# A change to a kernel

A Trainium2 kernel in raw Bass. Each change is traced through the code before it is run; then its result is given, and at the end why.

## The inputs

From the reference program:

~~~python
kernel_name = 'mk_cond_seq_d2_seqx_r8_9f6b7b'
~~~

The reference program's inputs, by name, type and shape:

~~~text
x: float32 [128, 32, 128]
cond_1024: float32 [128, 128]
L0_cond_Wqkv: float32 [128, 384]
L0_cond_bqkv: float32 [384]
L0_cond_Wproj: float32 [128, 128]
L0_cond_bproj: float32 [128]
L0_cond_W1: float32 [128, 512]
L0_cond_b1: float32 [512]
L0_cond_W2: float32 [512, 128]
L0_cond_b2: float32 [128]
L0_cond_Wt: float32 [128, 768]
L0_cond_bt: float32 [768]
L0_cond_g1: float32 [128]
L0_cond_be1: float32 [128]
L0_cond_g2: float32 [128]
L0_cond_be2: float32 [128]
L1_cond_norm1_w: float32 [128]
L1_cond_film1_w: float32 [128, 256]
L1_cond_film1_b: float32 [256]
L1_cond_q_w: float32 [128, 128]
L1_cond_q_b: float32 [128]
L1_cond_k_w: float32 [128, 128]
L1_cond_k_b: float32 [128]
L1_cond_v_w: float32 [128, 128]
L1_cond_v_b: float32 [128]
L1_cond_proj_w: float32 [128, 128]
L1_cond_proj_b: float32 [128]
L1_cond_norm2_w: float32 [128]
L1_cond_film2_w: float32 [128, 256]
L1_cond_film2_b: float32 [256]
L1_cond_mlp_w1: float32 [128, 512]
L1_cond_mlp_b1: float32 [512]
L1_cond_mlp_w2: float32 [512, 128]
L1_cond_mlp_b2: float32 [128]
~~~

## The kernel

This version passes the check below. Parts that the changes do not touch are left out, as marked.

~~~python
from contextlib import ExitStack
import concourse.bass as bass
from concourse import mybir
F32 = mybir.dt.float32
ALU = mybir.AluOpType
ACT = mybir.ActivationFunctionType
AX_X = mybir.AxisListType.X
P = 128
D = 128
NB = 128
L = 32
H, HD = 16, 8
FF = 512
NC = FF // P
TB = P // L
NT = NB * L // P
TG = 4
NG = NT // TG
GB = TG * TB
GN = TG * P
HQ = 4
VW = HD + 1
OW = H * VW
SCALE0 = HD ** -0.5
# ... lines 25 to 28 left out
W_AT, W_ALL = {}, 0
# ... lines 30 to 34 left out
C_AT, C_ALL = {}, 0
# ... lines 36 to 39 left out
def build(nc, x, cond, weights, columns, rows, out):
    with ExitStack() as ctx:
        def sb(name, shape):
            return ctx.enter_context(nc.sbuf_tensor(name, shape, F32))
        def sem(name):
            return ctx.enter_context(nc.semaphore(name))
        gates_d = nc.dram_tensor("gates_scratch", [NB, 2 * D], F32, kind="Internal").ap()
        values_d = nc.dram_tensor("values_scratch", [2, GN, OW], F32, kind="Internal").ap()
        X = sb("X", [P, NT, D])
# ... lines 49 to 57 left out
        vT, wvp, bcol = sb("vT", [D, D]), sb("wvp", [D, D]), sb("bcol", [D, 2, D])
        q_bias, k_bias, r_sums, r_mask = sb("q_bias", [D, 1]), sb("k_bias", [D, HQ]), sb("r_sums", [D, H]), sb("r_mask", [D, HQ])
# ... lines 60 to 62 left out
        stats, mv = sb("stats", [P, TG, 6]), sb("mv", [P, TG, 2])
        v_sb, mk, rstd, shift = (sb(n, [P, 2, TG]) for n in ("v_sb", "mk", "rstd", "shift"))
# ... lines 65 to 68 left out
        Vs = sb("Vs", [P, 2, TG * OW])
        Qx = sb("Qx", [P, 2, GB, HQ, L])
        Kx = sb("Kx", [P, 2, HQ, GN])
        Vx = sb("Vx", [P, 2, GB, HQ, HQ * VW])
# ... lines 73 to 77 left out
        xg, yG, gb = sb("xg", [P, 2, GN]), sb("yG", [P, GN]), sb("gb", [P, GN])
        max1, nmax1 = sb("max1", [P, TG]), sb("nmax1", [P, 2, TG])
        den1, rden1 = sb("den1", [P, 2, TG]), sb("rden1", [P, TG])
        gT = Qx[:, :, :, :, :].rearrange("p v (n b) a t -> p v n (b a t)", n=NC)
        bank = [ctx.enter_context(nc.psum_tensor(f"bank{i}", [P, 512], F32)) for i in range(8)]
        hT_ps, y_ps = bank[0], bank[1]
        x_in = [sem(f"x_in{i}") for i in range(5)]
        cond_in, col_in, row_in, wt_in, wrest_in, wmlp_in = (sem(n) for n in ("cond_in", "col_in", "row_in", "wt_in", "wrest_in", "wmlp_in"))
        consts_ready, zeros_ready = sem("consts_ready"), sem("zeros_ready")
        exp_c, dve_pre, bias_ready = sem("exp_c"), sem("dve_pre"), sem("bias_ready")
        condT_ready, ct_ready = sem("condT_ready"), sem("ct_ready")
        film_ready, gate_ready, ab_ready = sem("film_ready"), sem("gate_ready"), sem("ab_ready")
        gates_stored = sem("gates_stored")
        gates_in = [sem(f"gates_in{i}") for i in range(3)]
        fold_ready, fold_copied, rows_ready = sem("fold_ready"), sem("fold_copied"), sem("rows_ready")
        stats_done, mv_done, v_ready, rstd_ready = sem("stats_done"), sem("mv_done"), sem("v_ready"), sem("rstd_ready")
        pool_chain, dve_chain = sem("pool_chain"), sem("dve_chain")
        xhat_ready, hT_ready, hA_ready, h_ready = (
            sem(n) for n in ("xhat_ready", "hT_ready", "hA_ready", "h_ready"))
# ... lines 97 to 102 stand in the diff
        s_copied = sem("s_copied")
        s_ready, smax_ready, st_ready, pt_ready, pv_done = (
            sem(n) for n in ("s_ready", "smax_ready", "st_ready", "pt_ready", "pv_done"))
        s_used = [sem(f"s_used{i}") for i in range(2)]
        rden_ready, o_used, ot_ready, ot_moved = (sem(n) for n in ("rden_ready", "o_used", "ot_ready", "ot_moved"))
        qkv1_ready, qkv1_moved, s1_ready, s1_masked, max1_ready, sm1_ready, p1_ready, p1T_ready, p1T_moved, rden1_ready = (
            sem(n) for n in ("qkv1_ready", "qkv1_moved", "s1_ready", "s1_masked", "max1_ready", "sm1_ready", "p1_ready", "p1T_ready",
                             "p1T_moved", "rden1_ready"))
        u_ready, g_ready = sem("u_ready"), sem("g_ready")
        out_done = sem("out_done")
        def w(name, i=0, n=D):
            at = W_AT[name][0] + i * n
            return W[:, at:at + n]
        def c(name, i=0):
            at = C_AT[name][0] + i
            return col[:, at:at + 1]
        def r(name):
            return row[:, R_NAMES.index(name), :]
        def by_tile(ap):
            return ap.rearrange("p (t d) -> p t d", t=TG)
        def by_seq(ap):
            return ap.rearrange("p (b t) -> p b t", t=L)
        def wait(eng, s, n):
            if not isinstance(n, int) or n > 0:
                eng.wait_ge(s, n)
        def group_steps(eng, step, first=1, turns=3):
            for g in range(first):
                step(g, g % 2)
            with eng.Fori(0, turns) as i:
                step(i * 2 + first, first % 2)
                step(i * 2 + first + 1, (first + 1) % 2)
            for g in range(first + 2 * turns, NG):
                step(g, g % 2)
        def known(g, low, high):
            return not isinstance(g, int) or low <= g < high
        def x_group(gg):
            if isinstance(gg, int):
                g = gg % NG
                return slice(g * TG, (g + 1) * TG)
            return bass.ds(((gg) % NG) * TG, TG)
# ... lines 143 to 154 left out
        def _(sp):
            xv = x.rearrange("(i p) d -> p i d", p=P)
            ov = out.rearrange("(i p) d -> p i d", p=P)
            sp.dma_start(c_tok[:, :], cond).then_inc(cond_in, 16)
            sp.dma_start(X[:, 0:TG, :], xv[:, 0:TG, :]).then_inc(x_in[0], 16)
            lo, hi = W_AT["Wt"][0], W_AT["Wproj"][0]
# ... lines 161 to 164 left out
            def spread_q(g, p):
                wait(sp, s_ready, 4 * g - 4)
                sp.wait_ge(qkv_moved, 2 * g + 1)
                for a in range(HQ):
                    sp.dma_start(Qx[L * a:L * (a + 1), p, :, a, :], by_seq(Qs[L * a:L * (a + 1), p, :])).then_inc(q_spread[p], 16)
            def spread_v(g, p, k):
                sp.wait_ge(qkv_moved, 2 * g + 2)
                wait(sp, pv_done, 4 * g - 4)
                sp.dma_start(values_d[p].rearrange("(t x) w -> x t w", x=P),
                             Vs[:, p, :].rearrange("p (t w) -> p t w", t=TG)).then_inc(v_stored[p], 16)
                sp.wait_ge(v_stored[p], 16 * (k + 1))
# ... lines 176 to 187 stand in the diff
            def spread_gates(n, i, tiles):
                for b in range(TB):
                    sp.dma_start(gate[L * b:L * (b + 1), tiles, D * i:D * (i + 1)],
                                 src[b:b + 1, tiles, D * i:D * (i + 1)].broadcast_to([L, tiles.stop - tiles.start, D])).then_inc(gates_in[n], 16)
            spread_gates(0, 0, slice(0, NT // 2))
# ... lines 193 to 195 left out
            with sp.Fori(0, 2) as i:
                spread_v(i * 2 + 2, 0, i + 1)
                spread_q(i * 2 + 3, 1)
                spread_v(i * 2 + 3, 1, i + 1)
                spread_q(i * 2 + 4, 0)
            spread_v(6, 0, 3)
# ... lines 202 to 211 stand in the diff
            pool.memset(minus_half[:, :], -0.5).then_inc(pool_chain, 1)
            pool.wait_ge(pool_chain, 1)
            pool.affine_select(out=ident[:, :], in_=ident[:, :], compare_op=ALU.not_equal, fill=1.0, base=0,
                               pattern=[[-1, P]], channel_multiplier=1).then_inc(consts_ready, 1)
            def power(gg, p):
                pool.wait_ge(v_ready, gg + 1)
                wait(pool, xhat_ready, gg - 1)
                pool.tensor_tensor(rstd[:, p, :], v_sb[:, p, :], minus_half[:, :], ALU.pow).then_inc(pool_chain, 1)
                pool.wait_ge(pool_chain, gg + 2)
                pool.tensor_tensor(shift[:, p, :], mk[:, p, :], rstd[:, p, :], ALU.mult).then_inc(rstd_ready, 1)
            def add_shift(gg, p, phase=0, g=-1):
                pool.wait_ge(hA_ready, gg + 1)
                if phase == 0:
                    wait(pool, qkv_ready, 3 * (g + 1))
                elif phase == 2:
                    pool.wait_ge(qkv1_ready, 3 * (g + 1))
                else:
                    pool.wait_ge(u_ready, NC * ((phase // 2) * NG + g + 1))
                pool.tensor_tensor(by_seq(h[:, p, :]), by_seq(hA[:, p, :]),
                                   B[:, seqs(gg)].unsqueeze(2).broadcast_to([P, GB, L]), ALU.add).then_inc(h_ready, 1)
            def subtract_max(g, t):
                tile = 4 * g + t
                pool.wait_ge(smax_ready, tile + 1)
                pool.tensor_tensor(by_seq(Ss[:, 1, :]), by_seq(Sc[:, :]),
                                   smax[:, 1, :].unsqueeze(2).broadcast_to([P, TB * HQ, L]),
                                   ALU.subtract).then_inc(s_used[1], 1)
            def keep(phase, g, p):
# ... lines 239 to 241 left out
                if phase < 2:
                    wait(pool, xg_ready, gg)
                    pool.tensor_tensor(by_tile(gb[:, :]), gate[:, x_group(g), D * phase:D * (phase + 1)], bias,
                                       ALU.mult).then_inc(gb_ready, 1)
                    pool.wait_ge(gb_ready, gg + 1)
                    pool.tensor_tensor(by_tile(xg[:, p, :]), by_tile(gb[:, :]), X[:, x_group(g), :],
                                       ALU.add).then_inc(xg_ready, 1)
                else:
                    pool.tensor_tensor(by_tile(xg[:, p, :]), X[:, x_group(g), :], bias, ALU.add).then_inc(xg_ready, 1)
            def add_gated(phase, g, p):
                gg = phase * NG + g
                pool.wait_ge(y_used, gg + 2)
                at = x_group(g) if isinstance(g, int) else bass.ds((gg + NG) % NG * TG, TG)
# ... lines 255 to 264 stand in the diff
            pool.memset(yG[:, :], 0.0).then_inc(x_updated, 1)
            subtract_max(0, 1)
# ... lines 267 to 273 stand in the diff
                power(g + 3, 1 - p)
                first = isinstance(g, int) and g == 0
                if not first:
                    add_gated(0, g - 1, 1 - p)
                if known(g, 0, NG - 1):
                    subtract_max(g + 1, 1)
                if first:
                    for i in range(5):
                        pool.wait_ge(x_in[i], 16)
                    pool.wait_ge(gates_in[0], 16 * TB)
                    pool.wait_ge(rows_ready, 1)
                    keep(0, g, p)
            def scale_rows(gg, p):
# ... lines 287 to 291 left out
                at = x_group(gg % NG) if isinstance(gg, int) else bass.ds(gg % NG * TG, TG)
                pool.tensor_tensor(by_tile(xhat[:, p, :]), X[:, at, :],
                                   rstd[:, p, :].unsqueeze(2).broadcast_to([P, TG, D]), ALU.mult).then_inc(xhat_ready, 1)
            def attention1(g, p):
                power(2 * NG + g + 3, 1 - p)
                scale_rows(2 * NG + g + 3, 1 - p)
                if isinstance(g, int) and g == 0:
                    add_gated(1, 7, 1)
                keep(2, g, p)
                add_shift(2 * NG + g + 2, p, 2, g)
            def mlp(phase):
# ... lines 303 to 316 stand in the diff
            group_steps(pool, attention0)
            group_steps(pool, mlp(1))
            group_steps(pool, attention1)
            group_steps(pool, mlp(3), turns=2)
        @block.vector
        def _(dve):
# ... lines 323 to 339 left out
            link(dve.tensor_reduce(r_sums[:, :], ident[:, :].rearrange("p (n d) -> p n d", d=HD), AX_X, ALU.add))
            link(dve.tensor_reduce(r_mask[:, :], r_sums[:, :].rearrange("p (a r) -> p r a", a=HQ), AX_X, ALU.add))
            def row_stats(gg, tiles=range(TG)):
                for t in tiles:
# ... lines 344 to 355 stand in the diff
                dve.wait_ge(dve_chain, gg + 1)
                dve.scalar_tensor_tensor(out=v_sb[:, p, :], in0=sqm[:, :], scalar=kind[:, 2, one(gg)], in1=mv[:, :, 1],
                                         op0=ALU.add, op1=ALU.add).then_inc(v_ready, 1)
            def modulate(gg, p, stats_of=None):
                if stats_of is not None:
                    dve.wait_ge(stats_done, stats_of + 1)
                dve.wait_ge(hT_ready, gg + 1)
# ... lines 363 to 369 stand in the diff
                    dve.reciprocal(rden1[:, :], den1[:, p, :]).then_inc(rden1_ready, 1)
                    dve.wait_ge(rden1_ready, g + 1)
                dve.wait_ge(y_ready, gg + 1)
                if phase < 2:
                    dve.wait_ge(x_updated, gg + 1)
                    dve.tensor_tensor(by_tile(yG[:, :]), by_tile(y_ps[:, :]), gate[:, x_group(g), D * phase:D * (phase + 1)],
                                      ALU.mult).then_inc(y_used, 1)
                elif phase == 2:
                    dve.wait_ge(xg_ready, gg + 1)
                    for t in range(TG):
                        last = dve.scalar_tensor_tensor(
                            out=X[:, x_tile(g, t), :], in0=y_ps[:, P * t:P * (t + 1)], scalar=rden1[:, t:t + 1],
                            in1=xg[:, p, P * t:P * (t + 1)], op0=ALU.mult, op1=ALU.add)
# ... lines 383 to 389 stand in the diff
                    dve.wait_ge(s_ready, 4 * g + t + 1)
                    S = bank[4]
                else:
                    dve.wait_ge(s_copied, 2 * g + t // 2 + 1)
                    S = Sc
                dve.tensor_reduce(smax[:, t % 2, :], by_seq(S[:, :]), AX_X, ALU.max).then_inc(smax_ready, 1)
            def subtract_max(g, t):
                dve.wait_ge(smax_ready, 4 * g + t + 1)
                dve.tensor_tensor(by_seq(Ss[:, 0, :]), by_seq(bank[4][:, :]),
                                  smax[:, 0, :].unsqueeze(2).broadcast_to([P, TB * HQ, L]),
                                  ALU.subtract).then_inc(s_used[0], 1)
            def turn(g, t):
                dve.wait_ge(s_used[t % 2], 2 * g + t // 2 + 1)
                wait(dve, pt_ready, 4 * g + t - 1)
                dve.transpose(St[:, t % 2, :], Ss[:, t % 2, :]).then_inc(st_ready, 1)
            def o_bank(half):
                return bank[6 + half][:, 0:2 * OW].rearrange("p (n w) -> p n w", w=VW)
            def invert_sums(g, half):
                dve.wait_ge(pv_done, 4 * g + 2 * half + 2)
# ... lines 409 to 416 stand in the diff
            def softmax1(g, p, stats_of=None):
                dve.wait_ge(s1_ready, g + 1)
                dve.tensor_tensor(by_tile(Ss[:, p, :]), by_tile(bank[7][:, :]),
                                  mask[:, :].unsqueeze(1).broadcast_to([P, TG, P]), ALU.add).then_inc(s1_masked, 1)
                if stats_of is not None:
                    row_stats(stats_of, (0, 1))
                dve.wait_ge(s1_masked, g + 1)
                dve.tensor_reduce(max1[:, :], by_tile(Ss[:, p, :]), AX_X, ALU.max).then_inc(max1_ready, 1)
                if stats_of is not None:
                    row_stats(stats_of, (2, 3))
                    dve.wait_ge(stats_done, stats_of + 1)
                dve.wait_ge(max1_ready, g + 1)
                dve.tensor_scalar(nmax1[:, p, :], max1[:, :], -SCALE1, None, ALU.mult).then_inc(sm1_ready, 1)
            def first_stats(gg):
# ... lines 431 to 437 stand in the diff
            dve.wait_ge(exp_c, 1)
            link(dve.tensor_scalar(sT[:, :], eT[:, :], 1.0, None, ALU.add))
            link(dve.reciprocal(eT[:, :], sT[:, :]))
            dve.tensor_tensor(sT[:, :], cT[:, :], eT[:, :], ALU.mult).then_inc(y_used, 1)
# ... lines 442 to 447 left out
            def film0(phase, g_, be, sh):
                dve.wait_ge(film_ready, phase + 1)
                at = slice(phase * NB, (phase + 1) * NB)
                scale_ps = bank[6][:, (2 * phase + 1) * NB:(2 * phase + 2) * NB]
                shift_ps = bank[6][:, 2 * phase * NB:(2 * phase + 1) * NB]
                link(dve.tensor_scalar(t_mul[:, :], scale_ps, one_plus[:, phase:phase + 1], c(be), ALU.add, ALU.mult))
                dve.tensor_scalar(A[:, at], scale_ps, one_plus[:, phase:phase + 1], c(g_), ALU.add, ALU.mult)
                dve.scalar_tensor_tensor(out=B[:, at], in0=shift_ps, scalar=c("bt", sh), in1=t_mul[:, :],
                                         op0=ALU.add, op1=ALU.add).then_inc(ab_ready, 1)
            film0(0, "g1", "be1", 0)
            dve.tensor_scalar(k_bias[:, :], r_mask[:, :], c("bk"), None, ALU.mult).then_inc(bias_ready, 1)
# ... lines 459 to 465 stand in the diff
            dve.tensor_tensor(gate_b[:, D:2 * D], bank[4][:, D:2 * D], r("gate1"), ALU.add).then_inc(gate_ready, 1)
            film0(1, "g2", "be2", 3)
            dve.tensor_copy(bcol[:, 0, :], c("bv").broadcast_to([D, D]))
# ... lines 469 to 476 stand in the diff
                scale_ps = bank[7][:, (2 * phase - 4) * NB:(2 * phase - 3) * NB]
                shift_ps = bank[7][:, (2 * phase - 3) * NB:(2 * phase - 2) * NB]
# ... lines 479 to 491 stand in the diff
            def attention0(g, p):
                first = isinstance(g, int) and g == 0
                modulate(g + 2, p)
                if not first:
                    invert_sums(g - 1, 1)
                turn(g, 1)
                row_max(g, 2)
# ... lines 499 to 510 stand in the diff
                    row_max(g + 1, 0)
                normalise(g, p, 0)
# ... lines 513 to 519 stand in the diff
                    turn(g + 1, 0)
                    row_max(g + 1, 1)
                if first:
                    dve.wait_ge(gates_in[0], 16 * TB)
            def mlp(phase):
                def step(g, p):
# ... lines 526 to 546 stand in the diff
                if known(g, 1, NG):
                    softmax1(g - 1, 1 - p, 2 * NG + g + 3)
                else:
                    row_stats(2 * NG + g + 3)
                    dve.wait_ge(stats_done, 2 * NG + g + 4)
                aggregate(2 * NG + g + 3, 1 - p)
                if isinstance(g, int) and g == 0:
                    update(1, 7, 1)
                if known(g, 2, NG):
                    update(2, g - 2, p)
                modulate(2 * NG + g + 2, p)
            group_steps(dve, attention0)
# ... lines 559 to 565 stand in the diff
            lo, hi = W_AT["Wproj"][0], W_AT["W1_0"][0]
            act.dma_start(W[:, lo:hi], weights[:, lo:hi]).then_inc(wrest_in, 16)
# ... lines 568 to 572 left out
            def apply(gg, p):
                act.wait_ge(rstd_ready, gg + 1)
                if isinstance(gg, int) and gg == 3 * NG + 3:
                    act.wait_ge(hT_ready, gg)
                else:
                    wait(act, hT_ready, gg - 1)
                for t in range(TG):
                    last = act.activation(xhat[:, p, P * t:P * (t + 1)], X[:, x_tile(gg, t), :], ACT.Identity,
                                          bias=shift[:, p, t:t + 1], scale=rstd[:, p, t:t + 1])
                last.then_inc(xhat_ready, 1)
            def move_q(g, p, k):
                act.wait_ge(qkv_ready, 3 * g + 1)
                wait(act, q_spread[p], 16 * HQ * k)
                act.activation(Qs[:, p, :], bank[2][:, :], ACT.Identity, bias=q_bias[:, :], scale=SCALE0).then_inc(qkv_moved, 1)
# ... lines 587 to 593 left out
            def move_v(g, p, k):
                act.wait_ge(qkv_ready, 3 * g + 3)
                wait(act, v_stored[p], 16 * k)
                vs = Vs[:, p, :].rearrange("p (n w) -> p n w", w=VW)
                act.activation(vs[:, :, 0:HD], bank[2][:, :].rearrange("p (n d) -> p n d", d=HD),
                               ACT.Copy).then_inc(qkv_moved, 1)
            def exps(g, t):
                tile = 4 * g + t
                act.wait_ge(st_ready, tile + 1)
                wait(act, pv_done, tile - 3)
                act.activation(PT[:, t, :], St[:, t % 2, :], ACT.Exp).then_inc(pt_ready, 1)
            def copy_scores(g, t):
                act.wait_ge(s_ready, 4 * g + t + 1)
                wait(act, s_used[1], 2 * g + t // 2)
                act.activation(Sc[:, :], bank[5][:, :], ACT.Copy).then_inc(s_copied, 1)
# ... lines 609 to 627 stand in the diff
            move_q(1, 1, 0)
            def attention0(g, p, k):
                first = isinstance(g, int) and g == 0
# ... lines 631 to 651 stand in the diff
                attention0(i * 2 + 2, 0, i + 1)
            for g in range(5, NG):
                attention0(g, g % 2, g // 2)
            def mlp(phase):
                def step(g, p):
                    m_layer[0] = phase // 2
                    m = (phase // 2) * NG + g
                    first = isinstance(g, int) and g == 0
# ... lines 660 to 668 stand in the diff
            def exps1(g, p):
                act.wait_ge(sm1_ready, g + 1)
                act.wait_ge(x_updated, 2 * NG + g)
# ... lines 672 to 674 left out
                last.then_inc(p1_ready, 1)
            def move_p1(g, p):
                act.wait_ge(p1T_ready, g + 1)
                act.activation(PT[:, p, :], bank[6][:, :], ACT.Copy).then_inc(p1T_moved, 1)
            def move_qkv1(g, p, which):
                act.wait_ge(qkv1_ready, 3 * g + which + 1)
                if which == 0:
                    act.activation(Qs[:, p, :], bank[2][:, :], ACT.Identity, bias=c("q1b")).then_inc(qkv1_moved, 1)
                elif which == 1:
                    act.activation(Kx[:, p, 0, :], bank[3][:, :], ACT.Identity, bias=c("k1b")).then_inc(qkv1_moved, 1)
                else:
# ... lines 686 to 695 stand in the diff
            group_steps(act, mlp(1))
            group_steps(act, attention1, first=2)
            group_steps(act, mlp(3), turns=2)
        @block.tensor
        def _(pe):
# ... lines 701 to 723 left out
            def up(phase, g, p, chunks=range(NC)):
                m = (phase // 2) * NG + g
                pe.wait_ge(h_ready, phase * NG + g + 1)
                for n in chunks:
                    wait(pe, g_ready, NC * (m - 1) + n + 1)
                    last = pe.matmul(bank[2 + n][:, :], w(f"W1_{phase // 2}", n), h[:, p, :], start=True, stop=True)
                    last.then_inc(u_ready, 1)
# ... lines 731 to 737 left out
            def values0(g, p):
                pe.wait_ge(qkv_moved, 2 * g + 1)
                for t in range(TG):
                    last = pe.matmul(bank[2][:, P * t:P * (t + 1)], h[:, p, P * t:P * (t + 1)], w("Wqkv", 2),
                                     start=True, stop=True)
                last.then_inc(qkv_ready, 1)
            def scores0(g, p, t):
# ... lines 745 to 749 left out
                for b in range(TB):
                    at = P * t + L * b
# ... lines 752 to 754 left out
            def weigh0(g, p, t):
# ... lines 756 to 759 left out
                for q in range(HQ):
                    for b in range(TB):
                        at = (t % 2) * OW + q * HQ * VW
# ... lines 763 to 766 left out
            def output_T(g, p):
# ... lines 768 to 771 left out
                last.then_inc(ot_ready, 1)
            def project0(g, p):
                pe.wait_ge(ot_moved, g + 1)
                for t in range(TG):
                    last = pe.matmul(y_ps[:, P * t:P * (t + 1)], OTs[:, p, P * t:P * (t + 1)], w("Wproj"),
# ... lines 777 to 785 stand in the diff
            last.then_inc(film_ready, 1)
            pe.wait_ge(fold_copied, 1)
# ... lines 788 to 794 stand in the diff
            pe.wait_ge(rows_ready, 1)
            scores0(0, 0, 1)
            def attention0(g, p, k):
                first = isinstance(g, int) and g == 0
                rows_T(g + 2, p)
# ... lines 800 to 805 stand in the diff
                if known(g, 0, NG - 1):
                    values0(g + 1, 1 - p)
                if not first:
# ... lines 809 to 822 stand in the diff
                    scores0(g + 1, 1 - p, 1)
                if known(g, 0, NG - 2):
# ... lines 825 to 828 left out
            with pe.Fori(0, 2) as i:
                attention0(i * 2 + 1, 1, i)
# ... lines 831 to 846 stand in the diff
                pe.wait_ge(h_ready, 2 * NG + g + 1)
                wait(pe, qkv1_moved, 3 * g)
                pe.matmul(bank[2][:, :], w("q1"), h[:, p, :], start=True, stop=True).then_inc(qkv1_ready, 1)
                pe.matmul(bank[3][:, :], w("k1"), h[:, p, :], start=True, stop=True).then_inc(qkv1_ready, 1)
                for t in range(TG):
                    last = pe.matmul(bank[4][:, P * t:P * (t + 1)], h[:, p, P * t:P * (t + 1)], wvp[:, :],
                                     start=True, stop=True)
                last.then_inc(qkv1_ready, 1)
            def scores1(g, p):
                pe.wait_ge(qkv1_moved, 3 * g + 2)
                wait(pe, s1_masked, g)
                for t in range(TG):
                    at = slice(P * t, P * (t + 1))
                    last = pe.matmul(bank[7][:, at], Qs[:, p, at], Kx[:, p, 0, at], start=True, stop=True)
                last.then_inc(s1_ready, 1)
# ... lines 862 to 866 left out
            def values1(g, p):
                pe.wait_ge(p1T_moved, g + 1)
                pe.wait_ge(x_updated, 2 * NG + g + 1)
                for t in range(TG):
                    at = slice(P * t, P * (t + 1))
                    last = pe.matmul(y_ps[:, at], PT[:, p, at], Vs[:, p, at], start=True, stop=True)
                last.then_inc(y_ready, 1)
            def mlp(phase):
                def step(g, p):
                    gg = phase * NG + g
                    first = isinstance(g, int) and g == 0
                    if first and phase == 3:
                        values1(6, 0)
                    if first and phase == 1:
                        output_T(7, 1)
                    elif first:
# ... lines 883 to 916 stand in the diff
           L1_cond_v_w, L1_cond_v_b, L1_cond_proj_w, L1_cond_proj_b, L1_cond_norm2_w, L1_cond_film2_w,
           L1_cond_film2_b, L1_cond_mlp_w1, L1_cond_mlp_b1, L1_cond_mlp_w2, L1_cond_mlp_b2):
# ... lines 919 to 923 left out
    def chunks(m):
# ... lines 925 to 951 left out
~~~

## The check

Each version is built for the chip and then run in the instruction-level simulator with its race detector on. The run must end, and the outputs must be finite and agree with the reference within bounds. A version can fail by a data race, a semaphore race, a deadlock, NaN or inf, wrong values, a read of memory that it has not written, or a refusal by the build. The simulator fills memory that was never written with NaN and refuses most reads of bytes that still belong to an earlier tile.

## Change 1, to the kernel above

~~~diff
--- before.py
+++ after.py
@@ -97,6 +97,7 @@
         gb_ready, xg_ready, y_ready, y_used, x_updated = (
             sem(n) for n in ("gb_ready", "xg_ready", "y_ready", "y_used", "x_updated"))
         qkv_ready, qkv_moved, kx_ready = sem("qkv_ready"), sem("qkv_moved"), sem("kx_ready")
+        q0_placed = sem("q0_placed")
         q_spread = [sem(f"q_spread{i}") for i in range(2)]
         v_stored = [sem(f"v_stored{i}") for i in range(2)]
         v_spread = [sem(f"v_spread{i}") for i in range(2)]
@@ -176,12 +177,11 @@
                 src = values_d[p].rearrange("(b l) (a w) -> a l b w", l=L, a=HQ)
                 for a in range(HQ):
                     sp.dma_start(Vx[L * a:L * (a + 1), p, :, a, :], src[a]).then_inc(v_spread[p], 16)
-            sp.wait_ge(zeros_ready, 1)
-            spread_q(0, 0)
             sp.wait_ge(gate_ready, 1)
             sp.dma_start(gates_d, gate_b[:, :]).then_inc(gates_stored, 16)
             sp.wait_ge(zeros_ready, 2)
             spread_v(0, 0, 0)
+            sp.wait_ge(zeros_ready, 3)
             spread_q(1, 1)
             sp.wait_ge(gates_stored, 16)
             src = gates_d.rearrange("(i b) d -> b i d", b=TB)
@@ -202,10 +202,14 @@
             spread_q(7, 1)
             spread_v(7, 1, 3)
             spread_gates(2, 1, slice(0, NT))
-            for g in range(NG):
+            for g in range(NG - 1):
                 sp.wait_ge(x_updated, 3 * NG + 2 + g)
                 sp.dma_start(ov[:, x_group(g), :], X[:, x_group(g), :]).then_inc(out_done, 16)
-            sp.wait_ge(out_done, 16 * NG)
+            for half in range(2):
+                sp.wait_ge(x_updated, 4 * NG + 1 + half)
+                tiles = slice(NT - TG + 2 * half, NT - TG + 2 * half + 2)
+                sp.dma_start(ov[:, tiles, :], X[:, tiles, :]).then_inc(out_done, 16)
+            sp.wait_ge(out_done, 16 * (NG + 1))
         @block.gpsimd
         def _(pool):
             pool.memset(ident[:, :], 0.0)
@@ -255,10 +259,10 @@
                 pool.tensor_tensor(X[:, at, :], by_tile(yG[:, :]), by_tile(xg[:, p, :]), ALU.add).then_inc(x_updated, 1)
             pool.memset(Qx[:, :, :, :, :], 0.0).then_inc(zeros_ready, 1)
             power(0, 0)
-            pool.memset(Vx[:, 0, :, :, :], 0.0)
-            power(1, 1)
+            pool.memset(Vx[:, 0, :, :, :], 0.0).then_inc(zeros_ready, 1)
             pool.wait_ge(ab_ready, 1)
             add_shift(0, 0)
+            power(1, 1)
             pool.memset(Vx[:, 1, :, :, :], 0.0).then_inc(zeros_ready, 1)
             add_shift(1, 1)
             power(2, 0)
@@ -267,7 +271,7 @@
             def attention0(g, p):
                 add_shift(g + 2, p, 0, g)
                 if known(g, 1, NG):
-                    if p == 1:
+                    if p == 0:
                         pool.wait_ge(gates_in[1], 16 * TB)
                     keep(0, g, p)
                 subtract_max(g, 3)
@@ -303,14 +307,18 @@
                 def step(g, p):
                     gg = phase * NG + g
                     first = isinstance(g, int) and g == 0
+                    if phase == 1 and first:
+                        power(gg + 3, 1 - p)
+                        pool.wait_ge(gates_in[2], 16 * TB)
+                        keep(1, 0, 0)
+                        add_gated(0, 7, 1)
+                        add_shift(gg + 2, p, phase, g)
+                        return
                     if phase == 1 or known(g, 0, 6):
                         add_shift(gg + 2, p, phase, g)
                     if phase == 1 or known(g, 0, 5):
                         power(gg + 3, 1 - p)
-                    if phase == 1 and first:
-                        pool.wait_ge(gates_in[2], 16 * TB)
-                        add_gated(0, 7, 1)
-                    elif phase == 1:
+                    if phase == 1:
                         add_gated(1, g - 1, 1 - p)
                     keep(phase, g, p)
                 return step
@@ -344,12 +352,16 @@
                     last = dve.bn_stats(stats[:, t, :], X[:, x_tile(gg, t), :])
                 if tiles[-1] == TG - 1:
                     last.then_inc(stats_done, 1)
-            def aggregate(gg, p):
+            def aggregate(gg, p, layer0=False):
                 for t in range(TG):
                     last = dve.bn_aggr(mv[:, t, :], stats[:, t, :])
                 last.then_inc(mv_done, 1)
                 dve.wait_ge(mv_done, gg + 1)
                 wait(dve, rstd_ready, gg - 1)
+                if layer0:
+                    dve.tensor_scalar(mk[:, p, :], mv[:, :, 0], -1.0, None, ALU.mult).then_inc(dve_chain, 1)
+                    dve.tensor_scalar(v_sb[:, p, :], mv[:, :, 1], 1e-5, None, ALU.add).then_inc(v_ready, 1)
+                    return
                 dve.scalar_tensor_tensor(out=sqm[:, :], in0=mv[:, :, 0], scalar=kind[:, 0, one(gg)], in1=mv[:, :, 0],
                                          op0=ALU.mult, op1=ALU.mult).then_inc(dve_chain, 1)
                 dve.tensor_scalar(mk[:, p, :], mv[:, :, 0], kind[:, 1, one(gg)], None, ALU.mult)
@@ -363,7 +375,7 @@
                 wait(dve, h_ready, gg - 1)
                 dve.tensor_tensor(by_seq(hA[:, p, :]), by_seq(hT_ps[:, :]),
                                   A[:, seqs(gg)].unsqueeze(2).broadcast_to([P, GB, L]), ALU.mult).then_inc(hA_ready, 1)
-            def update(phase, g, p, y=y_ps):
+            def update(phase, g, p):
                 gg = phase * NG + g
                 if phase == 2:
                     dve.wait_ge(p1_ready, g + 1)
@@ -383,7 +395,7 @@
                     last.then_inc(x_updated, 1)
                 else:
                     dve.wait_ge(xg_ready, gg + 1)
-                    dve.tensor_tensor(X[:, x_group(g), :], by_tile(y[:, :]), by_tile(xg[:, p, :]),
+                    dve.tensor_tensor(X[:, x_group(g), :], by_tile(y_ps[:, :]), by_tile(xg[:, p, :]),
                                       ALU.add).then_inc(x_updated, 1)
             def row_max(g, t):
                 if t % 2 == 0:
@@ -409,8 +421,6 @@
                 dve.reciprocal(rden[:, half, :].unsqueeze(2), o_bank(half)[:, :, HD:VW]).then_inc(rden_ready, 1)
             def normalise(g, p, half):
                 dve.wait_ge(rden_ready, 2 * g + half + 1)
-                if half == 0:
-                    wait(dve, ot_ready, g - 1)
                 dve.tensor_tensor(On[:, p, 2 * P * half:2 * P * (half + 1)].rearrange("p (n d) -> p n d", d=HD),
                                   o_bank(half)[:, :, 0:HD], rden[:, half, :].unsqueeze(2).broadcast_to([P, 2 * H, HD]),
                                   ALU.mult).then_inc(o_used, 1)
@@ -431,7 +441,7 @@
                 dve.wait_ge(x_in[gg], 16)
                 row_stats(gg)
                 dve.wait_ge(stats_done, gg + 1)
-                aggregate(gg, gg % 2)
+                aggregate(gg, gg % 2, True)
             dve.wait_ge(condT_ready, 1)
             dve.tensor_copy(cT[:, :], bank[1][:, 0:NB]).then_inc(ct_ready, 1)
             first_stats(0)
@@ -459,7 +469,7 @@
             dve.wait_ge(ab_ready, 1)
             modulate(0, 0)
             dve.wait_ge(stats_done, 2)
-            aggregate(1, 1)
+            aggregate(1, 1, True)
             dve.wait_ge(row_in, 16)
             dve.wait_ge(film_ready, 2)
             dve.tensor_tensor(gate_b[:, 0:D], bank[4][:, 0:D], r("gate0"), ALU.add)
@@ -469,8 +479,21 @@
             dve.tensor_copy(bcol[:, 1, :], c("v1b").broadcast_to([D, D]))
             dve.wait_ge(fold_ready, 1)
             dve.tensor_copy(vT[:, :], bank[5][:, 0:D]).then_inc(fold_copied, 1)
+            dve.wait_ge(zeros_ready, 1)
+            dve.wait_ge(qkv_ready, 1)
+            for a in range(HQ):
+                at = slice(L * a, L * (a + 1))
+                last = dve.tensor_scalar(Qx[at, 0, :, a, :], by_seq(bank[2][at, :]), SCALE0, q_bias[at, :], ALU.mult, ALU.add)
+            last.then_inc(q0_placed, 1)
             modulate(1, 1)
             first_stats(2)
+            dve.wait_ge(fold_ready, 2)
+            dve.tensor_copy(wvp[:, :], bank[5][:, D:2 * D])
+            dve.tensor_tensor(r("bproj0"), bank[5][:, 2 * D:3 * D], r("bproj0"), ALU.add)
+            dve.tensor_tensor(r("bproj1"), bank[5][:, 3 * D:4 * D], r("bproj1"), ALU.add).then_inc(rows_ready, 1)
+            row_max(0, 0)
+            subtract_max(0, 0)
+            turn(0, 0)
             dve.wait_ge(film_ready, 3)
             for phase, (n_, f) in ((2, ("n1", "f1b")), (3, ("n2", "f2b"))):
                 at = slice(phase * NB, (phase + 1) * NB)
@@ -479,13 +502,6 @@
                 dve.tensor_scalar(A[:, at], scale_ps, one_plus[:, phase:phase + 1], c(n_), ALU.add, ALU.mult)
                 last = dve.tensor_scalar(B[:, at], shift_ps, c(f, 1), None, ALU.add)
             last.then_inc(ab_ready, 1)
-            dve.wait_ge(fold_ready, 2)
-            dve.tensor_copy(wvp[:, :], bank[5][:, D:2 * D])
-            dve.tensor_tensor(r("bproj0"), bank[5][:, 2 * D:3 * D], r("bproj0"), ALU.add)
-            dve.tensor_tensor(r("bproj1"), bank[5][:, 3 * D:4 * D], r("bproj1"), ALU.add).then_inc(rows_ready, 1)
-            row_max(0, 0)
-            subtract_max(0, 0)
-            turn(0, 0)
             row_max(0, 1)
             dve.wait_ge(x_in[3], 16)
             dve.wait_ge(x_in[4], 16)
@@ -499,12 +515,11 @@
                 if not first:
                     normalise(g - 1, 1 - p, 1)
                 subtract_max(g, 2)
-                row_stats(g + 3, (0, 1))
+                row_stats(g + 3)
                 turn(g, 2)
-                row_stats(g + 3, (2, 3))
                 dve.wait_ge(stats_done, g + 4)
                 row_max(g, 3)
-                aggregate(g + 3, 1 - p)
+                aggregate(g + 3, 1 - p, True)
                 invert_sums(g, 0)
                 turn(g, 3)
                 if known(g, 0, NG - 1):
@@ -513,7 +528,7 @@
                 if known(g, 0, NG - 1):
                     subtract_max(g + 1, 0)
                 if not first:
-                    if p == 1:
+                    if p == 0:
                         dve.wait_ge(gates_in[1], 16 * TB)
                     update(0, g - 1, 1 - p)
                 if known(g, 0, NG - 1):
@@ -526,21 +541,28 @@
                     gg = phase * NG + g
                     if isinstance(g, int) and g == 0:
                         if phase == 1:
-                            dve.wait_ge(gates_in[2], 16 * TB)
                             invert_sums(7, 1)
                             normalise(7, 1, 1)
                         else:
                             softmax1(7, 1)
                             update(2, 6, 0)
-                    if phase < 3 or not isinstance(g, int) or g < 5:
+                    first = isinstance(g, int) and g == 0
+                    if phase < 3 or known(g, 0, 5):
                         row_stats(gg + 3)
+                    if first and phase == 1:
+                        dve.wait_ge(stats_done, gg + 4)
+                        aggregate(gg + 3, 1)
+                        update(0, 7, 1)
+                        dve.wait_ge(gates_in[2], 16 * TB)
+                        modulate(gg + 2, p)
+                    elif phase < 3 or known(g, 0, 5):
                         modulate(gg + 2, p, gg + 3)
                         aggregate(gg + 3, 1 - p)
                     elif g < 6:
                         modulate(gg + 2, p)
-                    if isinstance(g, int) and g == 0:
-                        update(phase - 1, 7, 1)
-                    else:
+                    if first and phase == 3:
+                        update(2, 7, 1)
+                    elif not first:
                         update(phase, g - 1, 1 - p)
                 return step
             def attention1(g, p):
@@ -559,7 +581,12 @@
             group_steps(dve, mlp(1))
             group_steps(dve, attention1, first=2)
             group_steps(dve, mlp(3), turns=2)
-            update(3, 7, 1, bank[7])
+            dve.wait_ge(xg_ready, 4 * NG)
+            for half in range(2):
+                dve.wait_ge(y_ready, 4 * NG + half)
+                lo, hi = 2 * half, 2 * half + 2
+                dve.tensor_tensor(X[:, NT - TG + lo:NT - TG + hi, :], by_tile(bank[6 + half][:, :])[:, lo:hi, :],
+                                  by_tile(xg[:, 1, :])[:, lo:hi, :], ALU.add).then_inc(x_updated, 1)
         @block.scalar
         def _(act):
             act.dma_start(col[:, :], columns).then_inc(col_in, 16)
@@ -609,19 +636,24 @@
             def move_o(g, p):
                 act.wait_ge(ot_ready, g + 1)
                 act.activation(OTs[:, p, :], bank[1][:, :], ACT.Copy).then_inc(ot_moved, 1)
-            def gelus(m, p):
-                for n in range(NC):
+            def gelus(m, p, chunks=range(NC)):
+                for n in chunks:
                     act.wait_ge(u_ready, NC * m + n + 1)
                     bias = c("b1_0" if m_layer[0] == 0 else "b1_1", n)
                     act.activation(gT[:, p, n, :], bank[2 + n][:, :], ACT.Gelu, bias=bias).then_inc(g_ready, 1)
             m_layer = [0]
             apply(0, 0)
-            apply(1, 1)
             act.wait_ge(bias_ready, 1)
             act.dma_start(W[:, hi:], weights[:, hi:]).then_inc(wmlp_in, 16)
-            move_q(0, 0, 0)
+            apply(1, 1)
+            act.wait_ge(qkv_ready, 2)
+            vs = Vs[:, 0, :].rearrange("p (n w) -> p n w", w=VW)
+            for half in range(2):
+                act.activation(vs[:, 2 * H * half:2 * H * (half + 1), 0:HD],
+                               bank[1][:, 2 * P * half:2 * P * (half + 1)].rearrange("p (n d) -> p n d", d=HD),
+                               ACT.Copy).then_inc(qkv_moved, 1)
+            act.wait_ge(qkv_ready, 3)
             move_k(0, 0)
-            move_v(0, 0, 0)
             apply(2, 0)
             exps(0, 0)
             copy_scores(0, 1)
@@ -631,21 +663,22 @@
                 if known(g, 0, NG - 1):
                     move_k(g + 1, 1 - p, (0, 1))
                 exps(g, 1)
+                copy_scores(g, 3)
                 if known(g, 0, NG - 1):
                     move_k(g + 1, 1 - p, (2, 3))
-                copy_scores(g, 3)
-                exps(g, 2)
                 if known(g, 0, NG - 1):
                     move_v(g + 1, 1 - p, k if p == 0 else k + 1)
                 if not first:
                     move_o(g - 1, 1 - p)
+                exps(g, 2)
                 exps(g, 3)
-                apply(g + 3, 1 - p)
+                if known(g, 0, NG - 1):
+                    apply(g + 3, 1 - p)
                 if known(g, 0, NG - 1):
                     copy_scores(g + 1, 1)
                     exps(g + 1, 0)
                 if known(g, 0, NG - 2):
-                    move_q(g + 2, p, k + 1)
+                    move_q(g + 2, p, k if p == 0 else k + 1)
             attention0(0, 0, 0)
             with act.Fori(0, 2) as i:
                 attention0(i * 2 + 1, 1, i)
@@ -660,9 +693,12 @@
                     if first and phase == 3:
                         exps1(7, 1)
                         move_p1(7, 1)
-                    gelus(m, p)
+                    gelus(m, p, (0, 1))
                     if first and phase == 1:
                         move_o(7, 1)
+                    gelus(m, p, (2, 3))
+                    if first and phase == 1:
+                        apply(NG + 2, 0)
                     if phase < 3 or not isinstance(g, int) or g < 5:
                         apply(phase * NG + g + 3, 1 - p)
                 return step
@@ -686,10 +722,10 @@
                     act.activation(Vs[:, p, 0:GN], bank[4][:, :], ACT.Copy).then_inc(qkv1_moved, 1)
             def attention1(g, p):
                 first = isinstance(g, int) and g == 0
+                move_qkv1(g, p, 0)
+                move_qkv1(g, p, 1)
                 if not first:
                     exps1(g - 1, 1 - p)
-                move_qkv1(g, p, 0)
-                move_qkv1(g, p, 1)
                 move_qkv1(g, p, 2)
                 if not first:
                     move_p1(g - 1, 1 - p)
@@ -777,9 +813,11 @@
                                      start=True, stop=True)
                 last.then_inc(y_ready, 1)
             queries0(0, 0)
+            for t in range(TG):
+                last = pe.matmul(bank[1][:, P * t:P * (t + 1)], h[:, 0, P * t:P * (t + 1)], w("Wqkv", 2), start=True, stop=True)
+            last.then_inc(qkv_ready, 1)
             keys0(0, 0)
             rows_T(1, 1)
-            values0(0, 0)
             for m, name in enumerate(("film1", "film2")):
                 for n in range(2):
                     last = pe.matmul(bank[7][:, (2 * m + n) * NB:(2 * m + n + 1) * NB], w(name, n), cT[:, :], start=True, stop=True)
@@ -788,7 +826,7 @@
             pe.matmul(bank[5][:, D:2 * D], vT[:, :], w("proj1"), start=True, stop=True)
             pe.matmul(bank[5][:, 2 * D:3 * D], bcol[:, 0, :], w("Wproj"), start=True, stop=True)
             pe.matmul(bank[5][:, 3 * D:4 * D], bcol[:, 1, :], w("proj1"), start=True, stop=True).then_inc(fold_ready, 1)
-            pe.wait_ge(q_spread[0], 16 * HQ)
+            pe.wait_ge(q0_placed, 1)
             pe.wait_ge(kx_ready, HQ)
             scores0(0, 0, 0)
             queries0(1, 1)
@@ -800,6 +838,10 @@
                 scores0(g, p, 2)
                 if known(g, 0, NG - 1):
                     keys0(g + 1, 1 - p)
+                else:
+                    pe.wait_ge(wmlp_in, 16)
+                    pe.wait_ge(qkv_moved, 2 * NG)
+                    up(1, 0, 0, (0, 1))
                 pe.wait_ge(v_spread[p], 16 * HQ * (k + 1))
                 weigh0(g, p, 0)
                 scores0(g, p, 3)
@@ -809,14 +851,13 @@
                     output_T(g - 1, 1 - p)
                 weigh0(g, p, 1)
                 if known(g, 0, NG - 1):
-                    pe.wait_ge(q_spread[1 - p], 16 * HQ * ((k if p == 0 else k + 1) + 1))
+                    pe.wait_ge(q_spread[1 - p], 16 * HQ * (k + 1))
                     pe.wait_ge(kx_ready, HQ * (g + 2))
                     scores0(g + 1, 1 - p, 0)
                 if not known(g, 0, NG - 1):
                     pe.wait_ge(s_copied, 2 * NG)
                     pe.wait_ge(s_used[0], 2 * NG)
-                    pe.wait_ge(wmlp_in, 16)
-                    up(1, 0, 0)
+                    up(1, 0, 0, (2, 3))
                 if not first:
                     project0(g - 1, 1 - p)
                 if known(g, 0, NG - 1):
@@ -831,16 +872,18 @@
                 attention0(i * 2 + 2, 0, i + 1)
             for g in range(5, NG):
                 attention0(g, g % 2, g // 2)
-            def down(phase, g, p, y=y_ps):
+            def down(phase, g, p, y=(y_ps, y_ps)):
                 gg, m = phase * NG + g, (phase // 2) * NG + g
                 pe.wait_ge(g_ready, NC * (m + 1))
                 if phase == 1:
                     pe.wait_ge(y_used, gg + 1)
-                elif y is y_ps:
+                elif y[0] is y_ps:
                     pe.wait_ge(x_updated, gg + 1)
                 for t in range(TG):
+                    if y[0] is not y_ps and t == TG // 2:
+                        last.then_inc(y_ready, 1)
                     for n in range(NC):
-                        last = pe.matmul(y[:, P * t:P * (t + 1)], gT[:, p, n, P * t:P * (t + 1)],
+                        last = pe.matmul(y[t // 2][:, P * t:P * (t + 1)], gT[:, p, n, P * t:P * (t + 1)],
                                          w(f"W2_{phase // 2}", n), start=(n == 0), stop=(n == NC - 1))
                 last.then_inc(y_ready, 1)
             def qkv1(g, p):
@@ -883,34 +926,36 @@
                         up(phase, g, p, (0, 1, 2))
                         probs_T(7, 1)
                         up(phase, g, p, (3,))
-                    else:
+                    elif not (phase == 1 and isinstance(g, int) and g == 1):
                         up(phase, g, p)
+                    if first and phase == 1:
+                        up(1, 1, 1, (0, 1))
+                        project0(7, 1)
+                        up(1, 1, 1, (2, 3))
                     if phase < 3 or not isinstance(g, int) or g < 6:
                         rows_T(gg + 2, p)
                     if not first:
                         down(phase, g - 1, 1 - p)
-                    elif phase == 1:
-                        project0(7, 1)
-                    else:
+                    elif phase == 3:
                         values1(7, 1)
                 return step
             def attention1(g, p):
                 first = isinstance(g, int) and g == 0
                 if first:
                     pe.wait_ge(g_ready, NC * NG)
+                qkv1(g, p)
                 if known(g, 2, NG):
                     values1(g - 2, p)
-                qkv1(g, p)
                 if first:
                     down(1, 7, 1)
                 rows_T(2 * NG + g + 2, p)
+                scores1(g, p)
                 if known(g, 1, NG):
                     probs_T(g - 1, 1 - p)
-                scores1(g, p)
-            group_steps(pe, mlp(1))
+            group_steps(pe, mlp(1), first=2)
             group_steps(pe, attention1, first=2)
             group_steps(pe, mlp(3), turns=2)
-            down(3, 7, 1, bank[7])
+            down(3, 7, 1, (bank[6], bank[7]))
 def kernel(x, cond_1024, L0_cond_Wqkv, L0_cond_bqkv, L0_cond_Wproj, L0_cond_bproj, L0_cond_W1, L0_cond_b1,
            L0_cond_W2, L0_cond_b2, L0_cond_Wt, L0_cond_bt, L0_cond_g1, L0_cond_be1, L0_cond_g2, L0_cond_be2,
            L1_cond_norm1_w, L1_cond_film1_w, L1_cond_film1_b, L1_cond_q_w, L1_cond_q_b, L1_cond_k_w, L1_cond_k_b,
~~~

### Trace

1. Hunks in order.
- New semaphore `q0_placed`.
- SP: `spread_q(0, 0)` removed, `zeros_ready` waited to 2 and 3, last output stored in halves.
- Pool: Vx memsets each increment, `power(1, 1)` moved, `gates_in[1]` parity swapped, `mlp(1)` step 0 reordered.
- DVE: `aggregate` gets a `layer0` path, `normalise` loses its `ot_ready` wait, Q of group 0 placed from bank 2, prologue reordered, `mlp` step 0 reordered, final update split over banks 6 and 7.
- ACT: V of group 0 read from bank 1, `copy_scores`, `exps`, `apply`, `gelus`, `exps1` reordered.
- PE: group 0 values go to bank 1, `up` for phase 1 is split, `q_spread` counts change, `down` takes two banks, and `attention1` puts `qkv1` before `values1` and `scores1` before `probs_T`.

2. Group 0 Q. Pool zeroes Qx (`zeros_ready` 1); DVE waits that and `qkv_ready` 1, then writes `Qx[at, 0, :, a, :]` from `bank[2][at, :]`. Input, bias and output start at partition 32a, and [32, 16, 32] matches 512 columns. PE waits `q0_placed` 1 before `scores0(0, 0, 0)` and before `queries0(1, 1)` reuses bank 2. Both the reader and the bank's reuse are held.

3. `q_spread` counts. Half 0 now serves groups 2, 4, 6 (the group 2 call lies in omitted lines), half 1 serves 1, 3, 5, 7. PE waits `16 * HQ * (k + 1)` at g=0: half 1, 64, group 1; g=1: half 0, 64, group 2; g=3: half 0, 128, group 4; g=6, k=3: half 1, 256, group 7. `move_q` at g=0 uses k=0 and at g=1 uses 1, so half 1 needs 64, the spread of group 1. The counts agree.

4. Group 0 V. `qkv_ready` is now Q 1, V 2, K 3; ACT waits 2, then 3 before `move_k`. Two half copies bring `qkv_moved` to 2, which `spread_v(0, 0, 0)` needs. Bank 1 is next written by `output_T(0, 0)`, behind `weigh0(0, 0, 0)`, which follows the `v_spread[0]` wait and hence those copies.

5. `zeros_ready` is 1 for Qx, 2 for Vx half 0, 3 for Vx half 1. SP waits 2 before `spread_v(0, 0, 0)` and 3 before anything that uses Vx half 1. Pool reaches the third memset after `power(1, 1)`, which needs `v_ready` 2 from `aggregate(1, 1, True)`; DVE reaches that without needing Pool beyond `add_shift`. No cycle.

6. Does DVE order hold film bank 7? The phase 2 and 3 reads now come after `turn(0, 0)` but before `row_max(0, 1)`. `o_bank(1)` is bank 7 and is used from t=2, which needs `turn(0, 2)`, later in the DVE queue.

7. `normalise` without `ot_ready`: On[p] was read by `output_T(g-2, p)`. `invert_sums(g, 0)` waits `pv_done` 4g+2, from `weigh0(g, p, 1)`, which PE issues after `output_T(g-1)`. Closed by that wait.

8. `layer0`: `mk` is -mean and `v_sb` is var + 1e-5, with `dve_chain` still incremented once per gg, so `gg + 1` later still holds. The `kind` contents are left out. The groups with True reach gg 10, all in layer 0.

9. Gates: Pool and DVE wait `gates_in[1]` at p == 0, so first at g=2; `keep(0, 4)` is at g=4 and `update(0, 4)` at g=5. Both come after it.

10. Start of phase 1. PE `up(1, 0, 0, (0, 1))` in step 7 waits `qkv_moved` 16 for bank 2, and bank 3 was freed by `kx_ready` 32 waited at g=6. Then `up(1, 1, 1, (0, 1))` waits `g_ready` 1, 2; ACT issues those gelus before `move_o(7, 1)`, which `project0(7, 1)` needs. Next `rows_T(10)` needs `apply(NG + 2, 0)`, after gelus 2 and 3. DVE does `aggregate(11, 1)`, then `update(0, 7, 1)`; Pool `power(11)` needs `v_ready` 12, then `keep`, then `add_gated` at `y_used` 9 = 1 + 8. The chain advances. Lines 239 to 241 of `keep` are left out.

11. Ending. `y_ready` reaches 31 after `down(3, 6)`, then 32 and 33; DVE waits 32 and 33. `x_updated` becomes 33 and 34, matching SP's `4 * NG + 1 + half`. `out_done` is 16 * 9. PE puts t=0, 1 in bank 6 and t=2, 3 in bank 7, the same columns that DVE reads.

12. `attention1` on PE: `qkv1(g, p)` now precedes `values1(g - 2, p)`. What did the old order protect? `values1` reads `PT[:, p, at]` and `Vs[:, p, at]`. ACT's `move_qkv1(g, p, 2)` writes `Vs[:, p, 0:GN]` in the same half p, since g and g-2 share parity. Its only wait is `act.wait_ge(qkv1_ready, 3 * g + which + 1)`, and the `else:` branch goes straight to the activation.

13. Run g=2, p=0. PE: `qkv1(2, 0)` raises `qkv1_ready` to 9, then `values1(0, 0)` waits `p1T_moved` 1 and `x_updated` 17 and reads Vs half 0. ACT: `move_qkv1(2, 0, 0)`, `move_qkv1(2, 0, 1)`, `exps1(1, 1)`, then `move_qkv1(2, 0, 2)` at `qkv1_ready` 9, which overwrites Vs half 0. Formerly 9 came after `values1(0, 0)` on the PE queue; PE matmuls complete in program order, per the Trainium skill's "TensorE: Matmul & The Clock Gate". Now the increment says nothing about `values1(0, 0)`.

14. Does `exps1(1, 1)` order it instead? It waits `sm1_ready` 2 and `x_updated` 2*8+1 = 17. The 17 is the memset plus 16 updates of phases 0 and 1, so no phase 2 update is included. `sm1_ready` 2 comes from `softmax1(1, 1)`, which needs `s1_ready` 2, from `scores1(1, 1)`, on PE before `qkv1(2, 0)`. DVE's `update(2, 0, 0)`, the consumer of `values1(0, 0)`, comes after that softmax in its step. Nothing leads from `values1(0, 0)` to the ACT write.

15. Middle trip g=4: `exps1(3, 1)` waits `x_updated` 19 = 17 + updates of groups 0 and 1; `values1(2, 0)` is still not covered. At g=7, `exps1(6, 0)` waits 22, covering updates 0 to 4, not `values1(5, 1)`. The gap recurs on every trip from g=2.

16. The other half-buffers under the same swap: `move_p1(g-1)` writes PT half 1-p after `p1T_ready` g, whose `probs_T(g-1)` follows `values1(g-2)` and so `values1(g-3)`. Qs and Kx were read by `scores1(g-2)`, before `qkv1(g)`. Those are ordered; only Vs is not.

17. Forecast: the counts, banks and start-up chains close. The Vs half overwritten by ACT while `values1(g-2)` may read it has no ordering from g=2 on, independent of schedule. A data race on SBUF is the expected first failure, ahead of any wrong value.

Verdict before the run: it fails with a data race (chance of passing: 6 in 100).

### Result

The version failed with a data race.

~~~text
RaceCondition: Single-core race (core 0)
WRITE(Vs) without proper synchronization with prior op READ(Vs) which is PE instruction #1038, but this WRITE is only synchronized with PE instructions through #1037.
Prior Instruction I-4028 :  PE Matmult wait:S[x_updated]>=R[PE_tmp_4025] out=[dt.float32@bank1_set:[[512, 128], [1, 128]]] in=[dt.float32@Vs_set:[[1152, 128], [1, 128]], dt.float32@PT_set:[[2048, 128], [1, 128]]] start_tensor_calc=True stop_tensor_calc=True tile_size=(128, 128) tile_position=(0, 0) 
Current Instruction I-2738 : ACT Activation wait:S[qkv1_ready]>=R[Activation_tmp_2735] out=[dt.float32@Vs_set:[[1152, 128], [1, 512]]] in=[dt.float32@bank4_set:[[512, 128], [1, 512]], 0, 1, 0] func=ActivationFunctionType.Copy  update:S[qkv1_moved]++1
~~~

## Trying a fix

Steps 12 and 13 found this. PE #1038 is a `values1` matmul reading `Vs`; ACT's `qkv1_ready` wait reaches only #1037. The copy needs the completion of `values1(g - 2)`, which is `y_ready` 2 * NG + g - 1. Waiting there keeps the new PE order.

~~~diff
--- before.py
+++ after.py
@@ -720,4 +720,6 @@
                     act.activation(Kx[:, p, 0, :], bank[3][:, :], ACT.Identity, bias=c("k1b")).then_inc(qkv1_moved, 1)
                 else:
+                    if known(g, 2, NG):
+                        act.wait_ge(y_ready, 2 * NG + g - 1)
                     act.activation(Vs[:, p, 0:GN], bank[4][:, :], ACT.Copy).then_inc(qkv1_moved, 1)
             def attention1(g, p):
~~~

At g=2 the count is 17: eight `project0`, eight phase 1 `down` and `values1(0, 0)`. All come from PE in order. `values1(g - 2)` needs `move_p1(g - 2)` from ACT's previous step and the update of group g-3, neither behind the new wait, so no cycle appears. Later increments follow the counted ones. The remaining risk is a second fault in phase 2 or 3 hidden by this one, since some exponent and transpose lines are left out. Chance of passing: 84 in 100.

The patched version passed the check.

The run confirms that the `y_ready` wait orders the Vs copy after `values1(g - 2)` and that no further fault shows in the simulator; the patched version was not run on a chip. It cures the fault. It gives up only the freedom of ACT's V copy, and of what ACT queues behind it, to run before those matmuls complete; the new PE order stays. Putting `values1` back before `qkv1` would also mend it, by undoing that swap.

## Why change 1 failed

The deciding rule, from the Trainium skill's architecture overview, is that engines run in parallel and are ordered only by semaphores. Before the change, `values1` stood ahead of `qkv1` on the PE queue, so the count of `qkv1_ready` covered the reader by completion order. The new wait counts the increment that sits on the last reading matmul. Without it, a chip could read overwritten values (not run).

The trace in hindsight. Steps 12 to 14 decided it, and step 15 recounts correctly. Steps 2, 3, 4, 6, 7, 8, 10 and 16 lean in part on left-out lines (`queries0`, a spread call, `output_T`, `weigh0`, `kind`, `keep`, `probs_T`). The patched version keeps every hunk of the change, so its pass supports those closings in the simulator only; about a chip it settles nothing.

To carry over. When a reorder on an engine's queue moves a reader behind the instruction whose increment another engine waits on, recheck each buffer that engine then overwrites: the old count may have covered the reader only by queue position.
